# A change to a kernel

A Trainium2 kernel in Tile. Each change is traced through the code before it is run; then its result is given, and at the end why.

## The kernel

This version passes the check below. Parts that the changes do not touch are left out, as marked.

~~~python
from contextlib import ExitStack
import concourse.bass as bass
import concourse.tile as tile
from concourse import mybir
from concourse.masks import make_identity
from concourse._compat import with_exitstack
F32 = mybir.dt.float32
AF = mybir.ActivationFunctionType
ALU = mybir.AluOpType
AX = mybir.AxisListType
PSUM = bass.MemoryType.PSUM
DRAM = bass.MemoryType.DRAM
GROUPS = 32
GN_EPS = 1e-5
DECAY = 0.6
GAIN = 0.4
LN0_EPS = 1e-5
LN1_EPS = 1e-6
def rsqrt_eps(nc, pool, out, var, eps, neg_half, tag):
    rows, n = out.shape
    t = pool.tile([rows, n], F32, tag=tag, name=tag)
    nc.vector.tensor_scalar(t, var, eps, None, ALU.add)
    nc.gpsimd.tensor_tensor(out, t, neg_half[:rows, :n], ALU.pow)
def norm_steps(nc, pool, psum, tag, st, avg, count, neg_half):
# ... lines 25 to 27 left out
    rb = pool.tile([n, 2], F32, tag="gn_rb", name="gn_rb")
    t = {}
    def bank():
        return psum.tile([128, 512], F32, tag=tag, name="gn_ps")
    def means():
        ms = pool.tile([rows, n], F32, tag="gn_ms", name="gn_ms")
        nc.vector.tensor_reduce(ms, sv[:, :, :, 1], AX.X, ALU.add)
        t["ps"] = ps = bank()
        nc.tensor.matmul(ps[:, :n], avg, ms, start=True, stop=True)
        nc.tensor.matmul(ps[:n, n : n + 1], ms, avg[:, 0:1], start=True, stop=True)
    def squares():
        gm = pool.tile([rows, n], F32, tag="gn_gm", name="gn_gm")
        nc.vector.tensor_scalar(gm, t["ps"][:rows, :n], 1.0 / sub, None, ALU.mult)
        t["mean"] = mean = pool.tile([n, 1], F32, tag="gn_mean", name="gn_mean")
        nc.vector.tensor_scalar(mean, t["ps"][:n, n : n + 1], -1.0 / sub, None, ALU.mult)
        d = pool.tile([rows, n, sub], F32, tag="gn_d", name="gn_d", bufs=1)
# ... lines 44 to 50 left out
        ds = pool.tile([rows, n], F32, tag="gn_ds", name="gn_ds")
# ... lines 52 to 54 left out
    def powers():
        ve = pool.tile([n, 1], F32, tag="gn_ve", name="gn_ve")
        nc.vector.tensor_scalar(ve, t["ps"][:n, 0:1], 1.0 / sub, GN_EPS, ALU.mult, ALU.add)
        nc.gpsimd.tensor_tensor(rb[:, 0:1], ve, neg_half[:n, 0:1], ALU.pow)
    def shift():
        nc.vector.tensor_tensor(rb[:, 1:2], t["mean"], rb[:, 0:1], ALU.mult)
    return [means, squares, powers, shift], rb
@with_exitstack
def conv_blocks_kernel(
# ... lines 64 to 79 left out
    w1: bass.AP,
    b1: bass.AP,
    gamma: bass.AP,
    out: bass.AP,
):
    nc = tc.nc
    B, S, _, D = x.shape
    C = W_in.shape[1]
    EXP = w0.shape[1]
    assert x.shape[2] == S and D == 2 * S and C % 128 == 0 and EXP % 128 == 0
    NC = C // 128
    NE = EXP // 128
    GB = min(4, B)
    NG = B // GB
    L = 2 * S - 1
    GS = D // GROUPS
    const = ctx.enter_context(tc.tile_pool(name="const", bufs=1))
    dram = ctx.enter_context(tc.tile_pool(name="dram", bufs=1, space=DRAM))
    P_d = dram.tile([C, B, S, S], F32, name="P_d")
    M_d = dram.tile([S, C, B, S], F32, name="M_d")
    BP = B // 2
    PH = 3
    WV = S // PH
    X1_d = dram.tile([BP * S * PH + 1, D, WV, 2], F32, name="X1_d")
    NV = 2
    WQ = WV // NV
    Y_d = dram.tile([S * PH, BP, NV, D, 2 * WQ], F32, name="Y_d")
    Z0_d = dram.tile([C, 4 * 64 + 2], F32, name="Z0_d")
    HB = 21
    ZO = PH * (HB - 4)
    ZS = ZO + PH * 7
    ZW = 2 * ZS + 64
    Z1_d = dram.tile([D, PH, ZW + 64], F32, name="Z1_d")
    Z2_d = dram.tile([D, 64, ZW], F32, name="Z2_d")
    ident = const.tile([128, 128], F32, name="ident")
    make_identity(nc, ident)
    avg = const.tile([S, 128], F32, name="avg")
    nc.vector.memset(avg, 1.0 / S)
    neg_half = const.tile([128, 64], F32, name="neg_half")
    nc.vector.memset(neg_half, -0.5)
    ones = const.tile([64, 128], F32, name="ones")
    nc.vector.memset(ones, 1.0)
    with (
        tc.tile_pool(name="zprep", bufs=1) as zp,
        tc.tile_pool(name="zpsum", bufs=1, space=PSUM) as zps,
    ):
        k0 = zp.tile([128, NC, 3, 3], F32, name="k0")
        nc.sync.dma_start(
            k0.rearrange("p m a b -> p m (a b)"),
            conv_w.rearrange("(m p) o a b -> p m (o a b)", p=128),
        )
        z0 = zp.tile([128, NC, 4 * 64 + 2], F32, name="z0")
# ... lines 132 to 138 left out
        k1 = zp.tile([49, D], F32, name="k1")
        nc.sync.dma_start(k1, dw_kernel.rearrange("a b o c -> (a b) (o c)"))
        kps = zps.tile([128, 512], F32, name="kps")
        k1t = zp.tile([S, 2, 7, 7], F32, name="k1t")
# ... lines 143 to 146 left out
        z1 = zp.tile([S, 2, PH, ZW + 64], F32, name="z1")
# ... lines 148 to 169 left out
        pad = zp.tile([S, D * WV * 2 // S], F32, name="pad")
# ... lines 171 to 174 left out
    WA = 8
    DH = D - 128
# ... lines 177 to 182 left out
    with ExitStack() as ph:
        cp = ph.enter_context(tc.tile_pool(name="a_const", bufs=1))
        xp = ph.enter_context(tc.tile_pool(name="a_x", bufs=2))
        sp = ph.enter_context(tc.tile_pool(name="a_small", bufs=2))
        tp = ph.enter_context(tc.tile_pool(name="a_t", bufs=2))
        op = ph.enter_context(tc.tile_pool(name="a_out", bufs=3))
        ps_t = ph.enter_context(tc.tile_pool(name="a_ps_t", bufs=2, space=PSUM))
        ps_m = ph.enter_context(tc.tile_pool(name="a_ps_m", bufs=2 * NC, space=PSUM))
        win = cp.tile([128, 3, C], F32, name="win")
        for p, k, c in spans:
            nc.scalar.dma_start(win[p, k], W_in[c])
        bin_ = cp.tile([128, NC], F32, name="bin_")
        with nc.allow_non_contiguous_dma(reason="one bias per partition"):
            nc.scalar.dma_start(bin_, b_in.rearrange("(m p) -> p m", p=128))
        member = cp.tile([GROUPS, 2, GROUPS, GS], F32, name="member")
# ... lines 198 to 203 left out
        NL = 6
        NS = 3
        def load_a(t, b, q):
            w = slice(q * S // NL, (q + 1) * S // NL)
            nc.sync.dma_start(t[:, w, :], x[b, :, w, :])
        def stats_a(ximg):
            st = sp.tile([S, GROUPS, NS, 6], F32, tag="gn_st", name="gn_st")
            n = S // NS
            def step(i, g):
                nc.vector.bn_stats(
                    st[:, g, i], ximg[:, i * n : (i + 1) * n, g * GS : (g + 1) * GS]
                )
            last, rb = norm_steps(nc, sp, ps_t, "pt", st, avg, n * GS // 2, neg_half)
            cols = sp.tile([128, 3, 2], F32, tag="cols", name="cols")
            held = []
            def spread():
                ps = ps_t.tile([128, 512], F32, tag="pt", name="ps_col")
                for k, lo in enumerate((0, 128, DH)):
                    nc.tensor.matmul(
                        ps[:, 2 * k : 2 * k + 2],
                        memberf[:, lo : lo + 128],
                        rb,
                        start=True,
                        stop=True,
                    )
                held.append(ps)
            def keep():
                nc.vector.tensor_copy(cols.rearrange("p k a -> p (k a)"), held[0][:, 0:6])
            bn = [lambda i=i, g=g: step(i, g) for i in range(NS) for g in range(GROUPS)]
            return bn, last + [spread, keep], cols
        def turn(ximg, cols, t, xT, k):
            xw = ximg[:, t * WA : (t + 1) * WA].rearrange("p (j i) c -> p j (i c)", i=2)
            pt = ps_t.tile([128, WA // 2, S], F32, tag="pt", name="pt")
            for j in range(WA // 2):
                nc.tensor.transpose(
                    pt[:, j], xw[:, j, k * 128 : (k + 1) * 128], ident[:S, :S]
                )
            sc, bi = cols[:, k, 0:1], cols[:, k, 1:2]
            if k == 1:
                nc.vector.tensor_scalar(xT[:, k], pt, sc, bi, ALU.mult, ALU.add)
            else:
                nc.scalar.activation(xT[:, k], pt, AF.Identity, bias=bi, scale=sc)
        def project_full(xT):
            pms = {}
            for m in range(NC):
                for q in range(2):
                    pms[m, q] = ps_m.tile([128, WA // 2, S], F32, tag="pm", name="pm")
# ... lines 251 to 257 left out
            return pms
        def project_rest(xT, pms, po):
            for m in range(NC):
                for q in range(2):
# ... lines 262 to 280 left out
        def image(b):
            images[b] = t = xp.tile([S, S, D], F32, tag="ximg", name=f"ximg_{b}")
            return t
        with tc.manual_schedule():
# ... lines 285 to 290 left out
            xT = tp.tile([128, 3, WA // 2, S], F32, tag="xT", name="xT")
            for k in range(3):
                turn(ximg, cols, 0, xT, k)
            for b in range(B):
# ... lines 295 to 298 left out
                for t in range(n_t):
                    if more and t < NL:
                        load_a(nxt, b + 1, t)
                    def ahead(n):
                        if more and t >= 3:
                            for _ in range(n):
                                if bn:
                                    bn.pop(0)()
                    def end(n):
                        if more and t >= n_t - 2:
                            for _ in range(n):
                                last.pop(0)()
                    cur = xT
                    to = (ximg, cols, t + 1) if t + 1 < n_t else (nxt, nxt_cols, 0)
                    if t + 1 < n_t or more:
                        xT = tp.tile([128, 3, WA // 2, S], F32, tag="xT", name="xT")
# ... lines 315 to 317 left out
                    po = op.tile([128, NC, WA, S], F32, tag="po", name="po")
# ... lines 319 to 339 left out
    CC = 4
    HW = S // 2
    SQ = 1.0 - DECAY * DECAY
    KAPPA = 1.0 / (0.25 * GAIN * SQ)
    with ExitStack() as ph:
        cp = ph.enter_context(tc.tile_pool(name="b_const", bufs=1))
        ip = ph.enter_context(tc.tile_pool(name="b_in", bufs=3))
        wp = ph.enter_context(tc.tile_pool(name="b_work", bufs=3))
        op = ph.enter_context(tc.tile_pool(name="b_out", bufs=3))
        ps_c = ph.enter_context(tc.tile_pool(name="b_ps_c", bufs=1, space=PSUM))
        ps_l = ph.enter_context(tc.tile_pool(name="b_ps_l", bufs=4, space=PSUM))
        ps_a = ph.enter_context(tc.tile_pool(name="b_ps_a", bufs=2, space=PSUM))
        decay = ps_c.tile([128, B, S], F32, name="decay")
# ... lines 353 to 355 left out
        mix = cp.tile([128, 128], F32, name="mix")
        with tc.tile_pool(name="b_prep", bufs=1) as pp:
            dec = pp.tile([S, S], F32, name="dec")
            nc.vector.memset(dec, DECAY)
            nc.vector.memset(dec[:, 0:1], 0.0)
            up = pp.tile([S, S], F32, name="up")
            down = pp.tile([S, S], F32, name="down")
# ... lines 363 to 379 left out
        def load_b(i):
            c0 = i * CC
            band = ip.tile([128, CC, 3, 64], F32, tag="band", name=f"band0_{i}")
            pin = ip.tile([128, CC, B, S], F32, tag="pin", name=f"pin_{i}")
# ... lines 384 to 402 left out
        def conv_b(band, pin, c):
            loc = wp.tile([128, NG, GB * S], F32, tag="loc", name="loc")
            pls = [ps_l.tile([128, GB, S], F32, tag="pl", name="pl") for _ in range(2)]
# ... lines 406 to 424 left out
        def mix_b(loc, mo, c):
            for q in range(NG):
                pa = ps_a.tile([128, GB * S], F32, tag="pa", name="pa")
                nc.tensor.matmul(pa, mix, loc[:, q], start=True, stop=True)
                nc.scalar.copy(mo[:, c, q], pa)
        def scan_down(loc):
            z = wp.tile([128, NG, GB * S], F32, tag="z", name="z", bufs=4)
            zf = z.rearrange("p q n -> p (q n)")
            nc.vector.tensor_tensor_scan(
                zf, decay_f, loc.rearrange("p q n -> p (q n)"), 0.0, ALU.mult, ALU.add
            )
            ends = zf.rearrange("p (b h) -> p b h", h=S)[:, :, S - 1]
            nc.gpsimd.tensor_scalar(ends, ends, 1.0 / SQ, None, ALU.mult)
            return z
        def scan_up(z):
            zf = z.rearrange("p q n -> p (q n)")[:, ::-1]
            nc.vector.tensor_tensor_scan(zf, decay_f, zf, 0.0, ALU.mult, ALU.add)
        with tc.manual_schedule():
            loads = {0: load_b(0), 1: load_b(1)}
            locs, zs, mos = {}, {}, {}
            for n in range(C + 2):
                if n < C:
                    i, c = divmod(n, CC)
                    if c == 0:
# ... lines 449 to 451 left out
                        mos[i] = op.tile([128, CC, NG, GB * S], F32, tag="mo", name=f"mo_{i}")
# ... lines 453 to 472 left out
    WB = 2
    NH = PH
    WC = S // NH
    s1_pool = ExitStack()
    s1 = s1_pool.enter_context(tc.tile_pool(name="s1", bufs=1)).tile(
        [128, 2, 2, BP, GROUPS], F32, name="s1"
    )
    with ExitStack() as ph:
        cp = ph.enter_context(tc.tile_pool(name="c_const", bufs=1))
        xp = ph.enter_context(tc.tile_pool(name="c_x", bufs=2))
        ip = ph.enter_context(tc.tile_pool(name="c_in", bufs=4))
        sp = ph.enter_context(tc.tile_pool(name="c_small", bufs=2))
        ps_s = ph.enter_context(tc.tile_pool(name="c_ps_s", bufs=1, space=PSUM))
        ps_t = ph.enter_context(tc.tile_pool(name="c_ps_t", bufs=3, space=PSUM))
        ps_o = ph.enter_context(tc.tile_pool(name="c_ps_o", bufs=4, space=PSUM))
        wc = cp.tile([128, NC, D + 1], F32, name="wc")
        nc.vector.memset(wc, 1.0 / C)
        cst = cp.tile([S, D], F32, name="cst")
        with tc.tile_pool(name="c_prep", bufs=1) as pp:
            wo = pp.tile([128, NC, D], F32, name="wo")
            nc.sync.dma_start(wo, W_out.rearrange("(m p) d -> p m d", p=128))
            gb = pp.tile([128, 2, NC], F32, name="gb")
# ... lines 495 to 497 left out
            bo = pp.tile([S, D], F32, name="bo")
            nc.sync.dma_start(bo, b_out.partition_broadcast(S))
            mean_w = pp.tile([128, 128], F32, name="mean_w")
            nc.vector.memset(mean_w, 1.0 / C)
            lnb = pp.tile([128, NC, S], F32, name="lnb")
            ps = ps_s.tile([128, 512], F32, tag="gn_ps", name="ps_w")
# ... lines 504 to 517 left out
        def load_c(u):
# ... lines 519 to 522 left out
            mt = ip.tile([128, NC, WB, 2, S], F32, tag="mt", name="mt")
            for m in range(NC):
                nc.sync.dma_start(
                    mt[:, m].rearrange("c w b h -> c w (b h)"),
                    M_d[S - we : S - w : PH, m * 128 : (m + 1) * 128, b, :].rearrange(
                        "w c b h -> c w (b h)"
                    ),
                )
            xr = ip.tile([S, 2, WB, D], F32, tag="xr", name="xr", bufs=5)
            for i in range(2):
                nc.sync.dma_start(xr[:, i], x[2 * bp + i, :, w:we:PH, :])
            return mt, xr
        def block_c(mt, po, var, j, b):
            pt = ps_t.tile([128, C], F32, tag="pt", name="pt")
            lhs = [mt[:, m, WB - 1 - j, b, :] for m in range(NC)]
            for m in range(NC):
                nc.tensor.transpose(pt[:S, m * 128 : (m + 1) * 128], lhs[m], ident)
            for m in range(NC):
                nc.tensor.matmul(
                    po[:S, b], lhs[m], wc[:, m], start=(m == 0), stop=(m == NC - 1)
                )
            mean = sp.tile([S, 1], F32, tag="mean", name="mean", bufs=4)
            nc.scalar.copy(mean, po[:S, b, D:])
            sq = sp.tile([S, C], F32, tag="sq", name="sq", bufs=1)
            k = 2 * j + b
            nc.scalar.activation(
                sq, pt[:S], AF.Square, bias=mean, scale=-1.0, accum_out=var[:, k : k + 1]
            )
        def scale_c(var):
            ve = sp.tile([S, 2 * WB], F32, tag="ve", name="ve")
            nc.vector.tensor_scalar(ve, var, 1.0 / C, LN0_EPS * KAPPA**2, ALU.mult, ALU.add)
            rs = sp.tile([S, 2 * WB], F32, tag="rs", name="rs")
            nc.gpsimd.tensor_tensor(rs, ve, neg_half[:S, : 2 * WB], ALU.pow)
            return rs
        def finish_c(x1c, w, pos, rs, xr):
            for j in range(WB):
                for b in range(2):
                    k = 2 * j + b
                    nc.vector.scalar_tensor_tensor(
                        x1c[:, :, w + j, b],
                        pos[j][:S, b, :D],
                        rs[:, k : k + 1],
                        xr[:, b, j],
                        ALU.mult,
                        ALU.add,
                    )
        def group_steps(x1c, k, i):
            bp, part = divmod(k, NH)
            n = part * NS + i
            if n == 0:
                gn[0] = sp.tile([S, 2 * GROUPS, NH * NS, 6], F32, tag="gn_st", name="gn_st", bufs=1)
            st = gn[0]
            w = slice(i * WC // NS, (i + 1) * WC // NS)
            def step(b, g):
                nc.vector.bn_stats(
                    st[:, b * GROUPS + g, n], x1c[:, g * GS : (g + 1) * GS, w, b]
                )
            bn = [lambda b=b, g=g: step(b, g) for g in range(GROUPS) for b in range(2)]
            per = -(-len(bn) // (n_s - 1))
            steps = [bn[j : j + per] for j in range(0, len(bn), per)]
            if n < NH * NS - 1:
                return steps
            last, rb = norm_steps(nc, sp, ps_s, "gn_ps", st, avg, GS * WC // NS // 2, neg_half)
            held = []
            def spread():
                dg = sp.tile([2 * GROUPS, 2, 2 * GROUPS], F32, tag="gn_dg", name="gn_dg", bufs=1)
                for a in range(2):
                    nc.vector.tensor_scalar(
                        dg[:, a],
                        ident[: 2 * GROUPS, : 2 * GROUPS],
                        rb[:, a : a + 1],
                        None,
                        ALU.mult,
                    )
                ps = ps_s.tile([128, 512], F32, tag="gn_ps", name="ps_s1")
                nc.tensor.matmul(
                    ps[:, : 4 * GROUPS],
                    ones[: 2 * GROUPS],
                    dg.rearrange("p a g -> p (a g)"),
                    start=True,
                    stop=True,
                )
                held.append(ps)
            def keep():
                nc.vector.tensor_copy(
                    s1[:, :, :, bp],
                    held[0][:, : 4 * GROUPS].rearrange("p (a b g) -> p a b g", a=2, b=2),
                )
            return steps + [[step] for step in last + [spread, keep]]
        def store_c(x1c, k, q):
            c = slice(q * D // NX, (q + 1) * D // NX)
            bp, p = divmod(k, NH)
            r = bp * S * PH
            nc.sync.dma_start(X1_d[r + p : r + S * PH : PH, c], x1c[:, c])
        NS = 2
        NX = 16
        n_c = WC // WB
        n_s = n_c // NS
        n_u = BP * NH * n_c
        gn = [None]
        ahead = [load_c(0), load_c(1), load_c(2)]
        held = x1c = None
        steps, stores = [], []
        with tc.manual_schedule():
            for u in range(n_u + 1):
                if u + 3 < n_u:
                    ahead.append(load_c(u + 3))
                if stores:
                    stores.pop(0)()
                if held is not None:
                    rs = scale_c(held[1])
                if u < n_u:
                    mt, xr = ahead.pop(0)
                    nc.gpsimd.tensor_tensor(
                        xr.rearrange("p b w c -> p (b w) c"),
                        xr.rearrange("p b w c -> p (b w) c"),
                        cst.unsqueeze(1).to_broadcast([S, 2 * WB, D]),
                        ALU.add,
                    )
                    var = sp.tile([S, 2 * WB], F32, tag="var", name="var")
                    pos = [ps_o.tile([128, 2, D + 1], F32, tag="po", name="po") for _ in range(WB)]
                    for j in range(WB):
                        for b in range(2):
                            block_c(mt, pos[j], var, j, b)
                if steps:
                    for step in steps.pop(0):
                        step()
                if held is not None:
                    k, t = divmod(u - 1, n_c)
                    if t == 0:
                        x1c = xp.tile([S, D, WC, 2], F32, tag="x1c", name="x1c")
                    finish_c(x1c, t * WB, held[0], rs, held[2])
                    if (t + 1) % n_s == 0:
                        steps += group_steps(x1c, k, (t + 1) // n_s - 1)
                    if t == n_c - 1:
                        stores = [lambda q=q, x=x1c, k=k: store_c(x, k, q) for q in range(NX)]
                held = (pos, var, xr) if u < n_u else None
            for store in stores:
                store()
            for step in sum(steps, []):
                step()
    HG = HB - 6
    HC = GS
    CD = 2 * HC
    NB = (S - HB) // HG + 1
    NT = NB // 2
    KB = HB * PH
    assert (NB - 1) * HG + HB == S and NT == 3
    with ExitStack() as ph:
        cp = ph.enter_context(tc.tile_pool(name="d_const", bufs=1))
        ip = ph.enter_context(tc.tile_pool(name="d_in", bufs=5))
        op = ph.enter_context(tc.tile_pool(name="d_out", bufs=2))
        ps_y = ph.enter_context(tc.tile_pool(name="d_ps", bufs=4, space=PSUM))
        dwb = cp.tile([128, D // CD, HC], F32, name="dwb")
        for k in range(2):
            nc.scalar.dma_start(
                dwb[k * 64 : (k + 1) * 64],
                dw_bias.rearrange("(i k c) -> k i c", k=2, c=HC)[k].partition_broadcast(64),
            )
        def load_d(m):
            c = m * HC
            row = D * WV * 2
            xin = ip.tile([128, NT, BP, HC, 2 * WV], F32, tag="xin", name="xin")
            for t in range(NT):
# ... lines 687 to 695 left out
            band = ip.tile([128, HC, ZW], F32, tag="band", name="band1")
# ... lines 697 to 701 left out
        def scale_d(m, xin):
            xv = xin.rearrange("q t a c (v b) -> q t a c v b", b=2)
            for b in range(B):
                sc, sh = (s1[:, a, b % 2, b // 2, m : m + 1] for a in range(2))
                xw = xv[:, :, b // 2, :, :, b % 2]
                nc.vector.tensor_scalar(xw, xw, sc, sh, ALU.mult, ALU.add)
        def conv_d(pair, c, yo, i):
            pys = [
                [ps_y.tile([128, 2, BP, 2 * WV], F32, tag=f"py{a}", name=f"py{a}")
# ... lines 711 to 737 left out
        def store_d(yo, i):
            for bl in range(NB):
# ... lines 740 to 744 left out
                for k in range(2):
                    c = i * CD + k * HC
                    for lo, hi in pieces:
                        r = (S - HB - bl * HG) * PH
                        nc.gpsimd.dma_start(
                            Y_d[r + lo * PH : r + hi * PH, :, :, c : c + HC].rearrange(
                                "r b a c n -> r (b a) (c n)"
                            ),
# ... lines 753 to 757 left out
        with tc.manual_schedule():
# ... lines 759 to 761 left out
            for i in range(n_i):
# ... lines 763 to 769 left out
                yo = op.tile([128, NB, BP * NV, HC, 2 * WQ], F32, tag="yo", name=f"yo_{i}")
# ... lines 771 to 774 left out
    WH = 4
    WE = 2 * WH
    with ExitStack() as ph:
        cp = ph.enter_context(tc.tile_pool(name="e_const", bufs=1))
        ip = ph.enter_context(tc.tile_pool(name="e_in", bufs=2))
        sp = ph.enter_context(tc.tile_pool(name="e_small", bufs=3))
        tp = ph.enter_context(tc.tile_pool(name="e_t", bufs=2))
        ps_t = ph.enter_context(tc.tile_pool(name="e_ps_t", bufs=1, space=PSUM))
        ps_h = ph.enter_context(tc.tile_pool(name="e_ps_h", bufs=4, space=PSUM))
        ps_o = ph.enter_context(tc.tile_pool(name="e_ps_o", bufs=3, space=PSUM))
        w0w = cp.tile([128, 3, EXP], F32, name="w0w")
        w1g = cp.tile([128, NE, D], F32, name="w1g")
        b0g = cp.tile([128, NE], F32, name="b0g")
        b1g = cp.tile([128, 2], F32, name="b1g")
        with tc.tile_pool(name="e_prep", bufs=1) as pp:
            gb = pp.tile([128, 3, 2], F32, name="gb1")
            b0s = pp.tile([128, NE], F32, name="b0s")
            b1s = pp.tile([128, 2, 2], F32, name="b1s")
            with nc.allow_non_contiguous_dma(reason="one value per partition"):
                for p, k, c in spans:
                    nc.sync.dma_start(w0w[p, k], w0[c])
                    nc.sync.dma_start(gb[p, k, 0:1], ln_gamma[c].unsqueeze(1))
                    nc.sync.dma_start(gb[p, k, 1:2], ln_beta[c].unsqueeze(1))
                nc.sync.dma_start(b0s, b0.rearrange("(m p) -> p m", p=128))
                for a, v in enumerate((b1, gamma)):
                    nc.sync.dma_start(b1s[:, 0, a : a + 1], v[:128].unsqueeze(1))
                    for i in range(2):
                        nc.sync.dma_start(
                            b1s[i * DH : (i + 1) * DH, 1, a : a + 1], v[128:].unsqueeze(1)
                        )
            nc.sync.dma_start(w1g, w1.rearrange("(m p) d -> p m d", p=128))
            gm = pp.tile([128, D], F32, name="gm")
            nc.sync.dma_start(gm, gamma.partition_broadcast(128))
            nc.vector.tensor_tensor(b1g, b1s[:, :, 0], b1s[:, :, 1], ALU.mult)
            for m in range(NE):
                nc.vector.tensor_tensor(w1g[:, m], w1g[:, m], gm, ALU.mult)
            ps = ps_t.tile([128, 512], F32, tag="pt", name="ps_b0")
            for m in range(NE):
                for p, k, _ in spans[:2]:
                    nc.tensor.matmul(
                        ps[:, m : m + 1],
                        w0w[p, k, m * 128 : (m + 1) * 128],
# ... lines 817 to 819 left out
                    )
            nc.vector.tensor_tensor(b0g, b0s, ps[:, :NE], ALU.add)
            for k in range(3):
                nc.vector.tensor_scalar(
                    w0w[:, k], w0w[:, k], gb[:, k, 0:1], None, ALU.mult
                )
        def place(n):
            bp, n = divmod(n, PH * NV)
            return (bp, *divmod(n, NV))
        def load_e(n):
            bp, p, a = place(n)
            y = ip.tile([S, D, 2 * WQ], F32, tag="y", name=f"y_{n}")
            nc.sync.dma_start(y, Y_d[PH - 1 - p :: PH, bp, a])
            r = ip.tile([S, D, 2 * WQ], F32, tag="r", name=f"r_{n}")
            row = bp * S * PH
            nc.sync.dma_start(
                r,
                X1_d[row + p : row + S * PH : PH, :, a * WQ : (a + 1) * WQ, :].rearrange(
                    "h c v b -> h c (v b)"
                ),
            )
            return y, r
        n_y = BP * PH * NV
        per = WQ // WH
        n_u = n_y * per
        ins, mvs, rss, yns, yTs, outs = {}, {}, {}, {}, {}, {}
        def stats_e(u, j):
            n, t = divmod(u, per)
            if j == 0:
                if t == 0 and n == 0:
                    ins[0] = load_e(0)
                if t == 1 and n + 1 < n_y:
                    ins[n + 1] = load_e(n + 1)
                mvs[u] = sp.tile([S, WE, 2], F32, tag="mv", name="mv")
            st = sp.tile([S, 6], F32, tag="st", name="st", bufs=4)
            nc.vector.bn_stats(st, ins[n][0][:, :, t * WE + j])
            nc.vector.bn_aggr(mvs[u][:, j], st)
            if j == WE - 1:
                rss[u] = sp.tile([S, WE], F32, tag="rs", name="rs")
                rsqrt_eps(nc, sp, rss[u], mvs[u][:, :, 1], LN1_EPS, neg_half, "rs_ve")
        def norm_e(u, j):
            n, t = divmod(u, per)
            if j == 0:
                yns[u] = sp.tile([S, WE, D], F32, tag="yn", name="yn", bufs=2)
            nc.vector.tensor_scalar(
                yns[u][:, j],
                ins[n][0][:, :, t * WE + j],
                mvs[u][:, j, 0:1],
                rss[u][:, j : j + 1],
                ALU.subtract,
                ALU.mult,
            )
        def turn_in(u, k):
            if k == 0:
                yTs[u] = tp.tile([128, 3, WH, S], F32, tag="yT", name="yT")
            yp = yns[u].rearrange("p (j i) c -> p j (i c)", i=2)
            pt = ps_t.tile([128, WH, S], F32, tag="pt", name="pt")
            for j in range(WH):
                nc.tensor.transpose(
                    pt[:, j], yp[:, j, k * 128 : (k + 1) * 128], ident[:S, :S]
                )
            nc.vector.tensor_copy(yTs[u][:, k], pt[:, :, ::-1])
        def turn_out(u, j):
            of, ot_, xo = outs[u]
            n, t = divmod(u, per)
            r = ins[n][1][:, :, t * WE + 2 * j : t * WE + 2 * j + 2].rearrange("p c w -> p w c")
            pt = ps_t.tile([128, 3, 128], F32, tag="pt", name="pt")
            for k, src in enumerate((of[:, 0, j], of[:, 1, j], ot_[:, j])):
                nc.tensor.transpose(pt[:S, k], src, ident)
            o = xo[:, :, j]
            nc.vector.tensor_tensor(
                o[:, :, :128], pt[:S, 0:2], r[:, :, :128], ALU.add
            )
            nc.vector.tensor_tensor(
                o[:, :, 128:],
                pt[:S, 2].rearrange("p (i c) -> p i c", i=2),
                r[:, :, 128:],
                ALU.add,
            )
            if j == WH - 1:
                bp, p, a = place(n)
                w = (a * WQ + t * WH) * PH + p
                we = w + (WH - 1) * PH + 1
                for b in range(2):
                    nc.gpsimd.dma_start(out[2 * bp + b, :, w:we:PH, :], xo[:, b])
                del outs[u]
                if t == per - 1:
                    del ins[n]
        def first_layer(u, g, mb):
            yT = yTs[u].rearrange("p k j h -> p k (j h)")
            ms = (2 * mb, 2 * mb + 1)
            hps = {}
            for m in ms:
                for q in range(2):
                    hps[m, q] = ps_h.tile([128, WH * S], F32, tag="hp", name="hp")
                    nc.tensor.matmul(
                        hps[m, q],
                        w0w[:, 2 * q, m * 128 : (m + 1) * 128],
                        yT[:, 2 * q],
                        start=True,
                        stop=False,
                    )
            for m in ms:
                for q in range(2):
                    p = slice(q * DH, (q + 1) * DH)
                    nc.tensor.matmul(
                        hps[m, q],
                        w0w[p, 1, m * 128 : (m + 1) * 128],
                        yT[p, 1],
                        start=False,
                        stop=True,
                    )
            for m in ms:
                for q in range(2):
                    nc.scalar.activation(
                        g[:, m, q], hps[m, q], AF.Gelu, bias=b0g[:, m : m + 1], scale=1.0
                    )
        def second_layer_full(g, of, q):
            po = ps_o.tile([128, WH * S], F32, tag="po", name="po")
            for m in range(NE):
                nc.tensor.matmul(
                    po, w1g[:, m, :128], g[:, m, q], start=(m == 0), stop=(m == NE - 1)
                )
            nc.scalar.activation(
                of[:, q].rearrange("p j h -> p (j h)"),
                po,
                AF.Identity,
                bias=b1g[:, 0:1],
                scale=1.0,
            )
        def second_layer_rest(g, po, ms):
            for m in ms:
                for q in range(2):
                    nc.tensor.matmul(
                        po[q * DH : (q + 1) * DH],
                        w1g[:, m, 128:],
                        g[:, m, q],
                        start=(m == 0),
                        stop=(m == NE - 1),
                    )
        for j in range(WE):
            stats_e(0, j)
        for j in range(WE):
            norm_e(0, j)
        for k in range(3):
            turn_in(0, k)
        for j in range(WE):
            stats_e(1, j)
        for j in range(WE):
            norm_e(1, j)
        for u in range(n_u + 1):
            cur, nxt = u < n_u, u + 1 < n_u
            if cur:
                g = tp.tile([128, NE, 2, WH * S], F32, tag="g", name="g", bufs=1)
                of = tp.tile([128, 2, WH, S], F32, tag="of", name="of")
                ot_ = tp.tile([128, WH, S], F32, tag="ot", name="ot")
                xo = tp.tile([S, 2, WH, D], F32, tag="xo", name="xo")
            def ahead(i):
                if u + 2 < n_u:
                    if i < 4:
                        stats_e(u + 2, 2 * i)
                        stats_e(u + 2, 2 * i + 1)
                    else:
                        norm_e(u + 2, 2 * i - 8)
                        norm_e(u + 2, 2 * i - 7)
            for k in range(3):
                if cur:
                    first_layer(u, g, k)
                if nxt:
                    turn_in(u + 1, k)
                ahead(k)
            if nxt:
                del yns[u + 1]
            if u >= 1:
                turn_out(u - 1, 0)
            ahead(3)
            if cur:
                second_layer_full(g, of, 0)
            if u >= 1:
                turn_out(u - 1, 1)
            ahead(4)
            ahead(5)
            if cur:
                second_layer_full(g, of, 1)
            if u >= 1:
                turn_out(u - 1, 2)
            ahead(6)
            ahead(7)
            if cur:
                po = ps_o.tile([128, WH * S], F32, tag="po", name="po")
                second_layer_rest(g, po, range(NE))
                nc.scalar.activation(
                    ot_.rearrange("p j h -> p (j h)"),
                    po,
                    AF.Identity,
                    bias=b1g[:, 1:2],
                    scale=1.0,
                )
                outs[u] = (of, ot_, xo)
            if u >= 1:
                turn_out(u - 1, 3)
_INS = [
# ... lines 1022 to 1039 left out
def kernel(**inputs):
# ... lines 1041 to 1047 left out
    for name in _INS:
        a = _np.ascontiguousarray(inputs[name])
        arrays[f"in_{name}_dram"] = a
        args.append(
            nc.dram_tensor(
# ... lines 1053 to 1056 left out
    args.append(nc.dram_tensor("out_0_dram", shape, F32, kind="ExternalOutput").ap())
# ... lines 1058 to 1062 left out
~~~

## The check

Each version is built for the chip and then run in the instruction-level simulator with its race detector on. The run must end, and the outputs must be finite and agree with the reference within bounds. A version can fail by a data race, a semaphore race, a deadlock, NaN or inf, wrong values, a read of memory that it has not written, or a refusal by the build. The simulator fills memory that was never written with NaN and refuses most reads of bytes that still belong to an earlier tile. Tile gives a tile its slot at its first write; tiles of one tag take their slots in the order in which the code first writes them, while other ready work may be reordered; a deadlock over slots is found when the kernel is built. The race detector takes semaphore waits and drains, with what follows from them, as order. Queue order serves between TensorE's matmuls and transposes, except in the row-tile case below; on another engine it does not order a compute instruction's write after an earlier compute instruction's read, whatever the distance. It also counts as data races, when nothing orders them, two engines on one PSUM bank and 32-partition quadrant, reads included; two matmuls from different row tiles of one tiling mode into one bank and quadrant; and two Pool instructions in which different Q7 cores both read or both write the same 16 partitions, the cores being counted from each operand's start partition. A wait on an engine's compute instruction covers its earlier compute instructions. Most reads of SBUF or PSUM bytes last written under another tensor's name are refused, padding included.

## Change 1, to the kernel above

~~~diff
--- before.py
+++ after.py
@@ -101,6 +101,7 @@
     PH = 3
     WV = S // PH
     X1_d = dram.tile([BP * S * PH + 1, D, WV, 2], F32, name="X1_d")
+    X2_d = dram.tile([BP, PH, S, WV, 2, D], F32, name="X2_d")
     NV = 2
     WQ = WV // NV
     Y_d = dram.tile([S * PH, BP, NV, D, 2 * WQ], F32, name="Y_d")
@@ -554,18 +555,27 @@
             rs = sp.tile([S, 2 * WB], F32, tag="rs", name="rs")
             nc.gpsimd.tensor_tensor(rs, ve, neg_half[:S, : 2 * WB], ALU.pow)
             return rs
-        def finish_c(x1c, w, pos, rs, xr):
+        def finish_c(x1c, part, w, pos, rs, xr):
+            x1u = sp.tile([S, WB, 2, D], F32, tag="x1u", name="x1u", bufs=3)
             for j in range(WB):
                 for b in range(2):
                     k = 2 * j + b
                     nc.vector.scalar_tensor_tensor(
-                        x1c[:, :, w + j, b],
+                        x1u[:, j, b],
                         pos[j][:S, b, :D],
                         rs[:, k : k + 1],
                         xr[:, b, j],
                         ALU.mult,
                         ALU.add,
                     )
+            nc.gpsimd.dma_start(
+                X2_d[part // NH, part % NH, :, w : w + WB].rearrange("h v b c -> h (v b c)"),
+                x1u.rearrange("h v b c -> h (v b c)"),
+            )
+            nc.vector.tensor_copy(
+                x1c[:, :, w : w + WB].rearrange("h c v b -> h (v b) c"),
+                x1u.rearrange("h v b c -> h (v b) c"),
+            )
         def group_steps(x1c, k, i):
             bp, part = divmod(k, NH)
             n = part * NS + i
@@ -651,7 +661,7 @@
                     k, t = divmod(u - 1, n_c)
                     if t == 0:
                         x1c = xp.tile([S, D, WC, 2], F32, tag="x1c", name="x1c")
-                    finish_c(x1c, t * WB, held[0], rs, held[2])
+                    finish_c(x1c, k, t * WB, held[0], rs, held[2])
                     if (t + 1) % n_s == 0:
                         steps += group_steps(x1c, k, (t + 1) // n_s - 1)
                     if t == n_c - 1:
@@ -774,38 +784,33 @@
     s1_pool.close()
     WH = 4
     WE = 2 * WH
+    HE = 128 // WH
     with ExitStack() as ph:
         cp = ph.enter_context(tc.tile_pool(name="e_const", bufs=1))
         ip = ph.enter_context(tc.tile_pool(name="e_in", bufs=2))
         sp = ph.enter_context(tc.tile_pool(name="e_small", bufs=3))
         tp = ph.enter_context(tc.tile_pool(name="e_t", bufs=2))
-        ps_t = ph.enter_context(tc.tile_pool(name="e_ps_t", bufs=1, space=PSUM))
+        ps_t = ph.enter_context(tc.tile_pool(name="e_ps_t", bufs=2, space=PSUM))
         ps_h = ph.enter_context(tc.tile_pool(name="e_ps_h", bufs=4, space=PSUM))
-        ps_o = ph.enter_context(tc.tile_pool(name="e_ps_o", bufs=3, space=PSUM))
+        ps_o = ph.enter_context(tc.tile_pool(name="e_ps_o", bufs=2, space=PSUM))
         w0w = cp.tile([128, 3, EXP], F32, name="w0w")
         w1g = cp.tile([128, NE, D], F32, name="w1g")
         b0g = cp.tile([128, NE], F32, name="b0g")
-        b1g = cp.tile([128, 2], F32, name="b1g")
+        b1g = cp.tile([128, D], F32, name="b1g")
         with tc.tile_pool(name="e_prep", bufs=1) as pp:
             gb = pp.tile([128, 3, 2], F32, name="gb1")
             b0s = pp.tile([128, NE], F32, name="b0s")
-            b1s = pp.tile([128, 2, 2], F32, name="b1s")
             with nc.allow_non_contiguous_dma(reason="one value per partition"):
                 for p, k, c in spans:
                     nc.sync.dma_start(w0w[p, k], w0[c])
                     nc.sync.dma_start(gb[p, k, 0:1], ln_gamma[c].unsqueeze(1))
                     nc.sync.dma_start(gb[p, k, 1:2], ln_beta[c].unsqueeze(1))
                 nc.sync.dma_start(b0s, b0.rearrange("(m p) -> p m", p=128))
-                for a, v in enumerate((b1, gamma)):
-                    nc.sync.dma_start(b1s[:, 0, a : a + 1], v[:128].unsqueeze(1))
-                    for i in range(2):
-                        nc.sync.dma_start(
-                            b1s[i * DH : (i + 1) * DH, 1, a : a + 1], v[128:].unsqueeze(1)
-                        )
             nc.sync.dma_start(w1g, w1.rearrange("(m p) d -> p m d", p=128))
             gm = pp.tile([128, D], F32, name="gm")
             nc.sync.dma_start(gm, gamma.partition_broadcast(128))
-            nc.vector.tensor_tensor(b1g, b1s[:, :, 0], b1s[:, :, 1], ALU.mult)
+            nc.sync.dma_start(b1g, b1.partition_broadcast(128))
+            nc.vector.tensor_tensor(b1g, b1g, gm, ALU.mult)
             for m in range(NE):
                 nc.vector.tensor_tensor(w1g[:, m], w1g[:, m], gm, ALU.mult)
             ps = ps_t.tile([128, 512], F32, tag="pt", name="ps_b0")
@@ -826,33 +831,39 @@
         def place(n):
             bp, n = divmod(n, PH * NV)
             return (bp, *divmod(n, NV))
-        def load_e(n):
+        per = WQ // WH
+        n_y = BP * PH * NV
+        n_u = n_y * per
+        ys, rs_, mvs, rss, yns, yTs, gs, xos = {}, {}, {}, {}, {}, {}, {}, {}
+        def load_y(n):
             bp, p, a = place(n)
-            y = ip.tile([S, D, 2 * WQ], F32, tag="y", name=f"y_{n}")
-            nc.sync.dma_start(y, Y_d[PH - 1 - p :: PH, bp, a])
-            r = ip.tile([S, D, 2 * WQ], F32, tag="r", name=f"r_{n}")
-            row = bp * S * PH
-            nc.sync.dma_start(
-                r,
-                X1_d[row + p : row + S * PH : PH, :, a * WQ : (a + 1) * WQ, :].rearrange(
-                    "h c v b -> h c (v b)"
-                ),
-            )
-            return y, r
-        n_y = BP * PH * NV
-        per = WQ // WH
-        n_u = n_y * per
-        ins, mvs, rss, yns, yTs, outs = {}, {}, {}, {}, {}, {}
+            ys[n] = ip.tile([S, D, 2 * WQ], F32, tag="y", name=f"y_{n}")
+            nc.sync.dma_start(ys[n], Y_d[PH - 1 - p :: PH, bp, a])
+        def load_r(u):
+            n, t = divmod(u, per)
+            bp, p, a = place(n)
+            v = a * WQ + t * WH
+            rs_[u] = ip.tile([128, S // HE, 2 * D], F32, tag="r", name="r", bufs=4)
+            for k in range(S // HE):
+                nc.sync.dma_start(
+                    rs_[u][:, k],
+                    X2_d[bp, p, k * HE : (k + 1) * HE, v : v + WH].rearrange(
+                        "h v b c -> h v (b c)"
+                    ),
+                )
+        def bias_r(u):
+            r = rs_[u].rearrange("p k (b c) -> p (k b) c", b=2)
+            nc.gpsimd.tensor_tensor(
+                r, r, b1g.unsqueeze(1).to_broadcast([128, 2 * S // HE, D]), ALU.add
+            )
         def stats_e(u, j):
             n, t = divmod(u, per)
             if j == 0:
-                if t == 0 and n == 0:
-                    ins[0] = load_e(0)
-                if t == 1 and n + 1 < n_y:
-                    ins[n + 1] = load_e(n + 1)
+                if t == 0 and n + 1 < n_y:
+                    load_y(n + 1)
                 mvs[u] = sp.tile([S, WE, 2], F32, tag="mv", name="mv")
             st = sp.tile([S, 6], F32, tag="st", name="st", bufs=4)
-            nc.vector.bn_stats(st, ins[n][0][:, :, t * WE + j])
+            nc.vector.bn_stats(st, ys[n][:, :, t * WE + j])
             nc.vector.bn_aggr(mvs[u][:, j], st)
             if j == WE - 1:
                 rss[u] = sp.tile([S, WE], F32, tag="rs", name="rs")
@@ -863,7 +874,7 @@
                 yns[u] = sp.tile([S, WE, D], F32, tag="yn", name="yn", bufs=2)
             nc.vector.tensor_scalar(
                 yns[u][:, j],
-                ins[n][0][:, :, t * WE + j],
+                ys[n][:, :, t * WE + j],
                 mvs[u][:, j, 0:1],
                 rss[u][:, j : j + 1],
                 ALU.subtract,
@@ -871,42 +882,20 @@
             )
         def turn_in(u, k):
             if k == 0:
-                yTs[u] = tp.tile([128, 3, WH, S], F32, tag="yT", name="yT")
+                yTs[u] = tp.tile([128, 3, S, WH], F32, tag="yT", name="yT")
             yp = yns[u].rearrange("p (j i) c -> p j (i c)", i=2)
             pt = ps_t.tile([128, WH, S], F32, tag="pt", name="pt")
             for j in range(WH):
                 nc.tensor.transpose(
                     pt[:, j], yp[:, j, k * 128 : (k + 1) * 128], ident[:S, :S]
                 )
-            nc.vector.tensor_copy(yTs[u][:, k], pt[:, :, ::-1])
-        def turn_out(u, j):
-            of, ot_, xo = outs[u]
-            n, t = divmod(u, per)
-            r = ins[n][1][:, :, t * WE + 2 * j : t * WE + 2 * j + 2].rearrange("p c w -> p w c")
-            pt = ps_t.tile([128, 3, 128], F32, tag="pt", name="pt")
-            for k, src in enumerate((of[:, 0, j], of[:, 1, j], ot_[:, j])):
-                nc.tensor.transpose(pt[:S, k], src, ident)
-            o = xo[:, :, j]
-            nc.vector.tensor_tensor(
-                o[:, :, :128], pt[:S, 0:2], r[:, :, :128], ALU.add
-            )
-            nc.vector.tensor_tensor(
-                o[:, :, 128:],
-                pt[:S, 2].rearrange("p (i c) -> p i c", i=2),
-                r[:, :, 128:],
-                ALU.add,
-            )
-            if j == WH - 1:
-                bp, p, a = place(n)
-                w = (a * WQ + t * WH) * PH + p
-                we = w + (WH - 1) * PH + 1
-                for b in range(2):
-                    nc.gpsimd.dma_start(out[2 * bp + b, :, w:we:PH, :], xo[:, b])
-                del outs[u]
-                if t == per - 1:
-                    del ins[n]
-        def first_layer(u, g, mb):
-            yT = yTs[u].rearrange("p k j h -> p k (j h)")
+            nc.vector.tensor_copy(
+                yTs[u][:, k].rearrange("p h j -> p j h"), pt[:, :, ::-1]
+            )
+        def first_layer(u, mb):
+            if mb == 0:
+                gs[u] = tp.tile([128, NE, 2, WH * S], F32, tag="g", name="g")
+            yT, g = yTs[u].rearrange("p k h j -> p k (h j)"), gs[u]
             ms = (2 * mb, 2 * mb + 1)
             hps = {}
             for m in ms:
@@ -934,90 +923,66 @@
                     nc.scalar.activation(
                         g[:, m, q], hps[m, q], AF.Gelu, bias=b0g[:, m : m + 1], scale=1.0
                     )
-        def second_layer_full(g, of, q):
-            po = ps_o.tile([128, WH * S], F32, tag="po", name="po")
-            for m in range(NE):
-                nc.tensor.matmul(
-                    po, w1g[:, m, :128], g[:, m, q], start=(m == 0), stop=(m == NE - 1)
-                )
-            nc.scalar.activation(
-                of[:, q].rearrange("p j h -> p (j h)"),
-                po,
-                AF.Identity,
-                bias=b1g[:, 0:1],
-                scale=1.0,
-            )
-        def second_layer_rest(g, po, ms):
-            for m in ms:
-                for q in range(2):
+        def second_layer(u, k):
+            if k == 0:
+                xos[u] = tp.tile([128, S // HE, 2, D], F32, tag="xo", name="xo")
+            g, xo = gs[u], xos[u]
+            po = ps_o.tile([128, 2, D], F32, tag="po", name="po")
+            for q in range(2):
+                for m in range(NE):
                     nc.tensor.matmul(
-                        po[q * DH : (q + 1) * DH],
-                        w1g[:, m, 128:],
-                        g[:, m, q],
+                        po[:, q],
+                        g[:, m, q, k * 128 : (k + 1) * 128],
+                        w1g[:, m],
                         start=(m == 0),
                         stop=(m == NE - 1),
                     )
-        for j in range(WE):
-            stats_e(0, j)
-        for j in range(WE):
-            norm_e(0, j)
-        for k in range(3):
-            turn_in(0, k)
-        for j in range(WE):
-            stats_e(1, j)
-        for j in range(WE):
-            norm_e(1, j)
-        for u in range(n_u + 1):
-            cur, nxt = u < n_u, u + 1 < n_u
-            if cur:
-                g = tp.tile([128, NE, 2, WH * S], F32, tag="g", name="g", bufs=1)
-                of = tp.tile([128, 2, WH, S], F32, tag="of", name="of")
-                ot_ = tp.tile([128, WH, S], F32, tag="ot", name="ot")
-                xo = tp.tile([S, 2, WH, D], F32, tag="xo", name="xo")
-            def ahead(i):
-                if u + 2 < n_u:
-                    if i < 4:
-                        stats_e(u + 2, 2 * i)
-                        stats_e(u + 2, 2 * i + 1)
-                    else:
-                        norm_e(u + 2, 2 * i - 8)
-                        norm_e(u + 2, 2 * i - 7)
-            for k in range(3):
-                if cur:
-                    first_layer(u, g, k)
-                if nxt:
-                    turn_in(u + 1, k)
-                ahead(k)
-            if nxt:
-                del yns[u + 1]
-            if u >= 1:
-                turn_out(u - 1, 0)
-            ahead(3)
-            if cur:
-                second_layer_full(g, of, 0)
-            if u >= 1:
-                turn_out(u - 1, 1)
-            ahead(4)
-            ahead(5)
-            if cur:
-                second_layer_full(g, of, 1)
-            if u >= 1:
-                turn_out(u - 1, 2)
-            ahead(6)
-            ahead(7)
-            if cur:
-                po = ps_o.tile([128, WH * S], F32, tag="po", name="po")
-                second_layer_rest(g, po, range(NE))
-                nc.scalar.activation(
-                    ot_.rearrange("p j h -> p (j h)"),
-                    po,
-                    AF.Identity,
-                    bias=b1g[:, 1:2],
-                    scale=1.0,
-                )
-                outs[u] = (of, ot_, xo)
-            if u >= 1:
-                turn_out(u - 1, 3)
+            nc.vector.tensor_tensor(
+                xo[:, k].rearrange("p b c -> p (b c)"),
+                po.rearrange("p b c -> p (b c)"),
+                rs_[u][:, k],
+                ALU.add,
+            )
+            n, t = divmod(u, per)
+            bp, p, a = place(n)
+            w = (a * WQ + t * WH) * PH + p
+            we = w + (WH - 1) * PH + 1
+            for b in range(2):
+                nc.gpsimd.dma_start(
+                    out[2 * bp + b, k * HE : (k + 1) * HE, w:we:PH, :], xo[:, k, b]
+                )
+        assert S // HE == 3
+        with tc.manual_schedule():
+            load_y(0)
+            load_r(0)
+            for u in range(2):
+                for j in range(WE):
+                    stats_e(u, j)
+                for j in range(WE):
+                    norm_e(u, j)
+                if u == 0:
+                    for k in range(3):
+                        turn_in(0, k)
+            for u in range(n_u + 1):
+                for k in range(3):
+                    if u < n_u:
+                        first_layer(u, k)
+                    if u + 1 < n_u:
+                        turn_in(u + 1, k)
+                    if k == 0:
+                        if u + 1 < n_u:
+                            load_r(u + 1)
+                        if u < n_u:
+                            bias_r(u)
+                    if u + 2 < n_u:
+                        if k < 2:
+                            for j in range(4 * k, 4 * k + 4):
+                                stats_e(u + 2, j)
+                        else:
+                            for j in range(WE):
+                                norm_e(u + 2, j)
+                    if u >= 1:
+                        second_layer(u - 1, k)
 _INS = [
     "x",
     "L0_conv_W_in",
~~~

### Trace

1. The diff, hunk by hunk.
   - `X2_d`: new DRAM tile [BP, PH, S, WV, 2, D].
   - `finish_c`: `x1u` (tag "x1u", 3 slots) takes the Vector results. A Pool-queue DMA stores it to `X2_d`, and a Vector copy fills `x1c`. The call now passes `k`.
   - Phase E pools: `HE`; `e_ps_t` goes 1→2 and `e_ps_o` 3→2.
   - `b1g` becomes [128, D]; `b1s` goes.
   - `load_e` splits into `load_y` (tag "y"), `load_r` (tag "r", 4 slots) and `bias_r`.
   - `yT` becomes (h, j) ordered; `turn_out` goes.
   - `first_layer` allocates `g` (2 slots). `second_layer` uses `g` as the stationary operand, with `po` [128, 2, D], an add and output DMAs.
   - The main loop is rewritten under `tc.manual_schedule()`.

2. Sizes. With D=192, S=96, GS=6, WV=32, WQ=16, WH=4, WE=8, `per`=4, HE=32 and S//HE=3. The loop `for k in range(3)` over pairs of m makes NE=6. B and C are not printed.

3. Does `X2_d` receive every byte that `load_r` reads? `k` in phase C is `divmod(u - 1, n_c)[0]`, with `n_c`=16. `part // NH` is bp and `part % NH` is the phase p, the same split as in `store_c`.
   - Trips t=0, 1, 15 write v 0:2, 2:4, 30:32, all 96 rows, both b and all 192 channels.
   - `load_r` takes v = a*16 + t*4: 0 for the first tile, 28 for a=1, t=3, with rows 0:32, 32:64 and 64:96.
   
   Full cover, under the same name. Tile tracks the DRAM tile, so the sync-queue load waits on the Pool-queue stores.

4. Phase C, `x1u`. Four `scalar_tensor_tensor` calls fill [j, b] for j, b in 0..1, which is the whole tile, before the DMA and copy read it. The copy's output `"h c v b -> h (v b) c"` merges v (step 2) with b (step 1), which is legal. Its element (v, b, c) matches the input. `store_c` and `bn_stats` then see what the old code wrote directly.

5. Can the Pool queue stall in phase C? Per trip Pool issues the pow, the `xr` add and then the new DMA, which waits for the Vector fills. Those wait for the pow, already issued in front. The next trip's pow needs `ve`, which sits after the copy on Vector. The copy waits only for earlier Vector work and for `x1c`'s slot, whose `store_c` readers were issued earlier. Slot u of `x1u` waits for the DMA three trips back. Every wait points backward in program order; no cycle forms.

6. Space. `x1u` adds 3 × 3072 = 9216 bytes. The large tiles are `x1c` 2 × 49152, `xr` 5 × 3072, `gn_st` 9216 and, at NC=3, `mt` 4 × 4608. The printed tiles make roughly 165 kB, far below the 208 KiB usable. Phase E: `y` 49152, `r` 18432, `g` 36864, `yn` 12288, `yT` 9216, `xo` 9216, weights about 14600: near 150 kB. PSUM in E: 2+4+2 = 8 banks, and `po` is 384 fp32 = 1536 bytes, so one bank.

7. Orientation of `yT`. `pt[:, :, ::-1]` is [128, j, h], and the output view `"p h j -> p j h"` gives the same shape. Column h*4+j of `g` therefore holds row h, column j. Chunk k takes columns 128k..128k+127, so rows 32k..32k+31, partition = local h*4 + j. The `r` tile walks `[h, v, (b c)]` in the same order, and so does the output slice `[32, 4, 192]`. These agree.

8. Meaning of q. `yp` splits 8 columns as (j i), i being b. Chunk 0 and the lower half of chunk 1 hold b=0; the rest holds b=1. So q=b, `po[:, q]` lines up with (b c) in `rs_[u][:, k]`, and `out[2 * bp + b]` takes `xo[:, k, b]`.

9. Do the two groups of `po` in one bank spoil each other? For q=0, m=0..5 run with start at 0 and finish before q=1 starts. The Trainium skill's PSUM page says the first matmul's flag clears written-bits over the whole bank but not data. Group 0 adds nothing afterwards, so its sums stay and are read as data. TensorE completes in order.

10. Bias. The old form added b1*gamma on ScalarE. Now `b1g` is loaded by broadcast DMA on all 128 partitions and multiplied by `gm`; `bias_r` adds it to six 192-wide runs of `r`, in place on Pool, all from partition 0, all SBUF. `w1g` is scaled by `gm` as before. The value is unchanged.

11. Slot walk in E, trip u.
    - `load_r(u+1)` takes the slot of u-3, last read in trip u-2.
    - `g[u]` takes that of u-2, last read in trip u-1.
    - `yT[u+1]` replaces u-1.
    - `yn[u+2]`, at k=2, replaces `yn[u]`, whose last transpose was in trip u-1.
    - `load_y(n+1)` at `stats_e(4n, 0)` runs in trip 4n-2; the last reader of y n-1, `norm_e(4n-1)`, was in trip 4n-3.
    - `xo[u-1]` replaces u-3.
    - mv and rs, with 3 slots, replace u-1.
    
    First trips: `load_y(0)`, then `load_y(1)` inside `stats_e(0, 0)`. Last trip u=n_u runs only `second_layer(n_u-1)`. No slot is demanded before its readers were issued.

12. Order on Pool in E: `bias_r(u)` waits for a load issued in trip u-1. The pow for u+2 at k=1 comes ahead of the output DMAs of k=1, and `norm_e` follows at k=2. Program order is thus a valid serial order, so the manual schedule cannot lock.

13. Operand shapes of the DMAs. `rs_[u][:, k]` is [128, 384] against [32, 4, 384], and `xo[:, k, b]` is [128, 192] against [32, 4, 192]. Would that be refused or misplaced? Element counts are equal, 49152 and 24576, and the streams agree in order. The DMA page's hazard is an SBUF-side pattern stepping partitions in a later dim; as written the SBUF side has its 128 partitions in dim 0, so it does not arise. The Trainium skill does not say whether the builder demands equal shapes; no printed line shows it.

14. Engine rules. The `po` add has one PSUM input; `g` slices are 128 contiguous columns; output 192 fits a bank; `pt` now alternates between two banks. The removed ScalarE evacuations took their waits and buffers with them. `DH` and `spans` remain defined.

15. Weighing up. Addressing, slots, banks and values all close. The riskiest new access is the `X2_d` read in `load_r`, closed by the `finish_c` store over v 0..31; the unequal DMA shapes are the remaining doubt, without a line against them. The forecast is that it will pass.

Verdict before the run: it passes the check (chance of passing: 77 in 100).

### Result

The version passed the check. It also gave the right result on a Trainium2 chip.

## Why change 1 passed

A near version produced NaN or inf:

~~~text
NonfiniteError: X2_d_63 has 49152 nan elements, 100%
~~~

From that version to this one:

~~~diff
--- before.py
+++ after.py
@@ -556,5 +556,5 @@
             nc.gpsimd.tensor_tensor(rs, ve, neg_half[:S, : 2 * WB], ALU.pow)
             return rs
-        def finish_c(x1c, k, w, pos, rs, xr):
+        def finish_c(x1c, part, w, pos, rs, xr):
             x1u = sp.tile([S, WB, 2, D], F32, tag="x1u", name="x1u", bufs=3)
             for j in range(WB):
@@ -570,5 +570,5 @@
                     )
             nc.gpsimd.dma_start(
-                X2_d[k // NH, k % NH, :, w : w + WB].rearrange("h v b c -> h (v b c)"),
+                X2_d[part // NH, part % NH, :, w : w + WB].rearrange("h v b c -> h (v b c)"),
                 x1u.rearrange("h v b c -> h (v b c)"),
             )
~~~

The risky place is the index of the `X2_d` store in `finish_c`. Inside its loops stands `k = 2 * j + b`, which assigns a local `k`. With `WB = 2` it ends at 3. The parameter is named `part`, so the image and phase number passed by the caller, `finish_c(x1c, k, t * WB, held[0], rs, held[2])`, survives until `X2_d[part // NH, part % NH, :, w : w + WB]`.

In the near version the parameter was itself `k`. The loop overwrote it, so with `NH` = 3 every store went to index 3 // 3 = 1, 3 % 3 = 0. Each of the other (bp, p) blocks stayed unwritten, hence NaN in the simulator. The message says `X2_d_63 has 49152 nan elements, 100%`. One `load_r` piece is 32 × 4 × 384 = 49152 elements, so the refused read is likely the first, `X2_d[0, 0, 0:32, 0:4]`. That the local is overwritten is plain from the code; the NaN fill is the checker's stated rule.

With `part`, the stores reach each bp and p at w = 0, 2, ..., 30, over 96 rows, both b and all channels. `load_r` reads v = a*16 + t*4, at most 28:32, so each byte is written first, under the same name. The chip run of this version gave the right result; no chip run of the near version is shown.

The trace in hindsight. The forecast was right. Step 3 decided it: it matched the stores through `part // NH` and `part % NH` against the reads of `load_r`, and step 15 named that read as the riskiest. It did not remark that `k = 2 * j + b` in the same function would ruin the index had the parameter been called `k`, so the real trap was passed over, not closed by name.



The result settles the doubt of step 13: the build accepted [128, 384] against [32, 4, 384] and [128, 192] against [32, 4, 192], and the data landed right. The sizes C and B were not printed; the `mt` figure in step 6 rested on an assumed NC = 3.

To carry over. When a parameter is added to a Python helper that builds instructions, check that no loop inside reassigns the same name before the parameter is used as a DRAM index.
